# A change to a kernel

A Trainium2 kernel in raw Bass. Each change is traced through the code before it is run; then its result is given, and at the end why.

## The inputs

From the reference program:

~~~python
kernel_name = 'mk_adj_resnorm_d1_adj_64_b69400'
_drawn_inputs = setup_inputs
def setup_inputs(seed: int = 0):
    np.random.seed(seed)
    _w = jnp.asarray
    def _rec_inputs():
        import jax
        import jax.numpy as jnp
        _gk = jax.random.key(seed)
        x = -9.806e-05 + 1 * jax.random.normal(jax.random.fold_in(_gk, 1), (8192, 64), jnp.float32)
        _a = jax.random.bernoulli(jax.random.fold_in(_gk, 2), 0.000488281, (8192, 8192))
        _a = jnp.logical_or(_a, jnp.swapaxes(_a, -1, -2))
        _a = jnp.logical_or(_a, jnp.eye(8192, dtype=bool))
        adj = _a.astype(jnp.int32)
        return x, adj
    x, adj = _rec_inputs()
    def _L0_gnn_setup():
        import jax, jax.numpy as jnp
        import numpy as np
        ALPHA = 0.2
        NEG_BIG = -9000000000000000.0
        key = jax.random.key(seed)
        k1, k2, k3, k4, k5 = jax.random.split(key, 5)
        N, M, F_in, F_out = (8192, 8192, 64, 64)
        item_embs = jax.random.normal(k1, (N, F_in), dtype=jnp.float32)
        entity_embs = jax.random.normal(k2, (M, F_in), dtype=jnp.float32)
        adj = jax.random.randint(k3, (N, M), 0, 2, dtype=jnp.int32)
        W = jax.random.normal(k4, (F_in, F_out), dtype=jnp.float32)
        a = jax.random.normal(k5, (2 * F_out, 1), dtype=jnp.float32)
        return {'item_embs': item_embs, 'entity_embs': entity_embs, 'adj': adj, 'W': W, 'a': a}
    _L0_gnn_all = _L0_gnn_setup()
    _L0_gnn_in = {k: v for k, v in _L0_gnn_all.items() if k in ('entity_embs', 'W', 'a', )}
    del _L0_gnn_all
    return {
        "x": x,
        "adj": adj,
        "L0_gnn_entity_embs": _L0_gnn_in["entity_embs"],
        "L0_gnn_W": _L0_gnn_in["W"],
        "L0_gnn_a": _L0_gnn_in["a"],
    }
def setup_inputs(seed=0):
    import zlib
    import numpy as np
    out = dict(_drawn_inputs(seed))
    spreads = {}
    factors = {}
    for name, (base, spread) in spreads.items():
        noise = np.random.default_rng([zlib.crc32(name.encode()), seed]).standard_normal(out[name].shape)
        drawn = base * np.exp(spread * noise) if base else spread * noise
        out[name] = jnp.asarray(drawn.astype(out[name].dtype))
    for name, factor in factors.items():
        out[name] = (out[name] * factor).astype(out[name].dtype)
    return out
~~~

## The kernel

This version passes the check below. Lines that stand in the diff are not repeated here, as marked.

~~~python
from contextlib import ExitStack
import concourse.bass as bass
from concourse import mybir
ALU = mybir.AluOpType
ACT = mybir.ActivationFunctionType
AX_X = mybir.AxisListType.X
F32 = mybir.dt.float32
BF16 = mybir.dt.bfloat16
I32 = mybir.dt.int32
P = 128
ROWS_PER_SB = 512
RB = ROWS_PER_SB // P
GROUP_COLS = 2048
GT = GROUP_COLS // P
SLOTS = 6
EDGE = 2.0 ** -64
FROM_EDGE = 2.0 ** 64
NO_MAX = -3.0e38
ALPHA = 0.2
# ... lines 20 to 26 stand in the diff
for _kind in ORDER:
    _first = sum(2 if k == "A" else 1 for k, _, _ in ITEMS)
    ITEMS.append((_kind, _first, sum(1 for k, _, _ in ITEMS if k == _kind)))
NI = len(ITEMS)
NA = ORDER.count("A")
ND = ORDER.count("D")
assert 2 * NA + ND == GT and NA % 2 == 0 and ND == RB
A_AT = [i for i, (k, _, _) in enumerate(ITEMS) if k == "A"]
D_AT = [i for i, (k, _, _) in enumerate(ITEMS) if k == "D"]
SPREAD_S_AT, CLEAR_AT = 0, 7
AHEAD = 2
def item_before(kind, nth, back):
    count = NA if kind == "A" else ND
    wrapped = (nth - back) % count
    where = [i for i, (k, _, q) in enumerate(ITEMS) if k == kind and q == wrapped][0]
    return where + NI * ((nth - back) // count)
def build_gat_layer(nc, x, adj, ent, W, a, out):
    N, M = adj.shape
    F = W.shape[0]
    FA = F + 1
    JT = M // P
    G = M // GROUP_COLS
    SB = N // ROWS_PER_SB
    assert W.shape[1] == F and N == SB * ROWS_PER_SB and M == G * GROUP_COLS
    with ExitStack() as ctx:
        def sb_t(name, shape, dt=F32):
            return ctx.enter_context(nc.sbuf_tensor(name, shape, dt))
        def sem(name):
            return ctx.enter_context(nc.semaphore(name))
        adj_in = sb_t("adj_in", [P, RB, GROUP_COLS], I32)
        mask = sb_t("mask", [P, SLOTS, RB, GROUP_COLS], BF16)
        t_row = sb_t("t_row", [P, M], BF16)
        ent_aug = sb_t("ent_aug", [P, JT, FA])
        probs_a = sb_t("probs_a", [P, 2, 2 * ROWS_PER_SB])
        probs_d = sb_t("probs_d", [P, 2, ROWS_PER_SB])
        s_row = sb_t("s_row", [P, 2, ROWS_PER_SB])
        x_sb = sb_t("x_sb", [P, X_BUFS, RB, F])
        t_col = sb_t("t_col", [P, JT])
        t_hi = sb_t("t_hi", [P, JT])
        t_lo = sb_t("t_lo", [P, JT])
        t_below = sb_t("t_below", [P, JT])
        t_ends_part = sb_t("t_ends_part", [P, 2])
        t_ends_col = sb_t("t_ends_col", [2, 1])
        t_ends_diag = sb_t("t_ends_diag", [2, 2])
        t_ends = sb_t("t_ends", [P, 2])
        t_ref = sb_t("t_ref", [P, 1])
        t_least = sb_t("t_least", [P, 1])
        t_shift = sb_t("t_shift", [P, 1])
        ident = sb_t("ident", [P, P])
        ident_bf = sb_t("ident_bf", [P, P], BF16)
        ones = sb_t("ones", [P, P])
        zeros_bf = sb_t("zeros_bf", [P, ROWS_PER_SB], BF16)
        w_in = sb_t("w_in", [F, F])
        w_t = sb_t("w_t", [F, F])
        a_in = sb_t("a_in", [F, 2])
# ... lines 82 to 88 stand in the diff
        t_max = sb_t("t_max", [P, RB])
        top = sb_t("top", [P, RB])
        guard = sb_t("guard", [P, RB])
        v_col = sb_t("v_col", [P, RB])
# ... lines 93 to 99 stand in the diff
        square = sb_t("square", [P, RB, F])
        halves = sb_t("halves", [P, RB, F // 2])
        stat = sb_t("stat", [P, 4, RB])
        minus_half = sb_t("minus_half", [P, RB])
        res = sb_t("res", [P, RB, F])
        z_a = ctx.enter_context(nc.psum_tensor("z_a", [P, 2, 2 * ROWS_PER_SB], F32))
# ... lines 106 to 112 stand in the diff
        consts_made = sem("consts_made")
        setup_pe = sem("setup_pe")
        setup_dve = sem("setup_dve")
        setup_self = sem("setup_self")
        t_diag_made = sem("t_diag_made")
# ... lines 118 to 133 stand in the diff
        z_masked = sem("z_masked")
        probs_made = sem("probs_made")
        probs_used = sem("probs_used")
# ... lines 137 to 143 stand in the diff
        x_tiles = x.rearrange("(s r p) f -> s p r f", r=RB, p=P)
        out_tiles = out.rearrange("(s r p) f -> s p r f", r=RB, p=P)
        scratch = mask[:, SLOTS - 1].bitcast(F32)
        scratch = scratch.rearrange("p r c -> p (r c)")[:, 0:JT * F].rearrange("p (t f) -> p t f", f=F)
        T_SPREADS = JT // RB
        assert (CYCLE * G) % SLOTS == 0 and CYCLE % X_BUFS == 0 and (SB - 4) % CYCLE == 0
        block = ctx.enter_context(nc.Block())
        def pick(tensor, index):
            names = " ".join("abc"[:len(tensor.shape) - 2])
            return tensor[:, bass.ds(index, 1)].rearrange(f"p o {names} -> p (o {names[0]}) {names[1:]}"
                                                          if names else "p o -> p o")
        def wait_apart(engine, *waits):
            values = [(signal, engine.to_reg(value)) for signal, value in waits]
            engine.wait_ge(pool_done, 3)
            for signal, value in values:
                engine.wait_ge(signal, value)
        @block.sync
        def _(sp):
# ... lines 162 to 193 stand in the diff
            nc.gpsimd.memset(minus_half[:], -0.5).then_inc(pool_done, 1)
            pool.wait_ge(pool_done, 2)
            nc.gpsimd.affine_select(out=ident[:], in_=ident[:], compare_op=ALU.not_equal, fill=1.0, base=0,
# ... lines 197 to 239 stand in the diff
                act.wait_ge(t_spread, q + 1)
                nc.scalar.activation(t_row[:, q * ROWS_PER_SB:(q + 1) * ROWS_PER_SB], z_a[:, q % 2, 0:ROWS_PER_SB],
                                     ACT.Copy).then_inc(t_row_made, 1)
            def leaky(s, g, k):
                _, first, nth = ITEMS[k]
                n = s * G + g
                wait_apart(act, (probs_made, n * NI + (NI + item_before("A", nth, 2) + 1)))
                for u in range(2):
                    ins = nc.scalar.activation(z_a[:, nth % 2, u * ROWS_PER_SB:(u + 1) * ROWS_PER_SB],
                                               pick(s_row, s % 2), ACT.Relu,
                                               bias=t_hi[:, bass.ds(g * GT + (first + u), 1)])
                ins.then_inc(z_a_written, 1)
            def exponential(s, g, k):
                kind, first, nth = ITEMS[k]
                n = s * G + g
                wait_apart(act, (z_masked, n * NI + (SLOTS * NI + k + 1)),
                           (probs_used, n * NI + (NI + item_before(kind, nth, 2) + 1)))
                z, probs = (z_a, probs_a) if kind == "A" else (z_d, probs_d)
                for u in range(2 if kind == "A" else 1):
                    cols = slice(u * ROWS_PER_SB, (u + 1) * ROWS_PER_SB)
                    ins = nc.scalar.activation(probs[:, nth % 2, cols], z[:, nth % 2, cols], ACT.Exp,
                                               bias=t_lo[:, bass.ds(g * GT + (first + u), 1)])
                ins.then_inc(probs_made, 1)
            def group(s, g, following=None, next_rows=False):
                for k in range(NI):
                    if ITEMS[k][0] == "A":
                        nxt = [i for i in A_AT if i > k]
                        if nxt:
                            leaky(s, g, nxt[0])
                        elif following is not None:
                            if next_rows:
                                act.wait_ge(s_kept, s + 2)
                            leaky(*following, 0)
                    exponential(s, g, k)
            def elu(s):
# ... lines 275 to 285 stand in the diff
                    group(s, G - 1, (s + 1, 0), next_rows=True)
            act.sem_inc(probs_made, NI)
            act.wait_ge(banks_marked, 1)
            act.wait_ge(s_kept, 1)
            leaky(0, 0, 0)
            superblock(0, first=True)
            with act.Fori(1, SB - 1) as s:
                superblock(s)
            superblock(SB - 1, last=True)
            elu(SB - 1)
        @block.tensor
        def _(pe):
            pe.wait_ge(small_in, 48)
            pe.wait_ge(consts_made, 1)
            pe.transpose(acc[0:F, 0, 0:F], w_in[:], ident[0:F, 0:F]).then_inc(setup_pe, 1)
            pe.wait_ge(setup_dve, 1)
# ... lines 302 to 316 stand in the diff
            mm.then_inc(ent_summed, 1)
            pe.wait_ge(t_row_made, T_SPREADS)
            for half in range(2):
                for b in range(2):
                    pe.matmul(z_a[:, half, b * ROWS_PER_SB:(b + 1) * ROWS_PER_SB], zeros_bf[:, 0:P], zeros_bf[:],
                              start=True, stop=True)
                mm = pe.matmul(z_d[:, half, :], zeros_bf[:, 0:P], zeros_bf[:], start=True, stop=True)
            mm.then_inc(banks_marked, 1)
            def add_mask(s, g, k, parity):
                kind, first, nth = ITEMS[k]
                n = s * G + g
                if kind == "A":
                    pe.wait_ge(z_a_written, n * NA + (nth + 1))
                    banks = [z_a[:, nth % 2, 0:ROWS_PER_SB], z_a[:, nth % 2, ROWS_PER_SB:2 * ROWS_PER_SB]]
                else:
                    pe.wait_ge(z_d_written, n * ND + (nth + 1))
                    banks = [z_d[:, nth % 2, :]]
                slot = pick(mask, n % SLOTS)
                for u, z in enumerate(banks):
                    for r in range(RB):
                        mm = pe.matmul(z[:, r * P:(r + 1) * P], slot[:, r, (first + u) * P:(first + u + 1) * P],
                                       v_diag[:, parity, r * P:(r + 1) * P],
                                       start=False, stop=True, skip_group_check=True)
                mm.then_inc(z_masked, 1)
            def weigh(s, g, k, parity):
                kind, first, nth = ITEMS[k]
                n = s * G + g
                pe.wait_ge(probs_made, n * NI + (NI + k + 1))
                for u in range(2 if kind == "A" else 1):
                    for r in range(RB):
                        c = (u * RB + r) * P
                        lhs = probs_a[:, nth % 2, c:c + P] if kind == "A" else probs_d[:, nth % 2, c:c + P]
# ... lines 349 to 361 stand in the diff
                            add_mask(s, g, k + AHEAD, parity)
                        else:
                            add_mask(s, g + 1, k + AHEAD - NI, parity)
                        weigh(s, g, k, parity)
                for k in range(NI):
                    if k + AHEAD < NI:
# ... lines 368 to 388 stand in the diff
            superblock(SB - 1, 1, last=True)
        @block.vector
        def _(dve):
            nc.vector.memset(ones[:], 1.0).then_inc(setup_self, 1)
            nc.vector.memset(zeros_bf[:], 0.0).then_inc(setup_self, 1)
            nc.vector.memset(ent_aug[:, :, F:FA], 1.0).then_inc(setup_self, 1)
            dve.wait_ge(pool_done, 3)
            nc.vector.tensor_copy(ident_bf[:], ident[:]).then_inc(setup_self, 1)
            dve.wait_ge(setup_self, 4)
            dve.sem_inc(consts_made, 1)
            dve.wait_ge(small_in, 48)
            for c in range(2):
                nc.vector.tensor_scalar(a_rep[:, c, :], ones[0:F, :], a_in[:, c:c + 1], None, ALU.mult
                                        ).then_inc(setup_self, 1)
            dve.wait_ge(setup_pe, 1)
            dve.wait_ge(setup_self, 6)
# ... lines 405 to 416 stand in the diff
            nc.vector.tensor_reduce(t_ends_part[:, 0:1], t_col[:], AX_X, ALU.max)
            dve.wait_ge(setup_self, 8)
# ... lines 419 to 425 stand in the diff
            nc.vector.tensor_copy(t_ends[:], acc[:, 1, 0:2]).then_inc(setup_self, 1)
            dve.wait_ge(setup_self, 9)
# ... lines 428 to 458 stand in the diff
                                               t_max_part[:, r, g:g + 1]).then_inc(max_made, 1)
            def leaky(s, g, nth, fresh=False):
                first = ITEMS[D_AT[nth]][1]
                if not fresh:
                    dve.wait_ge(probs_made, (s * G + g) * NI + (NI + item_before("D", nth, 2) + 1))
                nc.vector.tensor_scalar(z_d[:, nth % 2, :], pick(s_row, s % 2),
                                        t_hi[:, bass.ds(g * GT + first, 1)], 0.0, ALU.add, ALU.max
                                        ).then_inc(z_d_written, 1)
            def chain(signal, rounds_done, steps):
                taken = []
                def then(ins):
                    taken.append(1)
                    assert len(taken) <= steps
# ... lines 472 to 492 stand in the diff
                then(nc.vector.scalar_tensor_tensor(out=top[:], in0=top[:], scalar=t_ref[:], in1=s_col[:],
                                                    op0=ALU.add, op1=ALU.add))
                then(nc.vector.scalar_tensor_tensor(out=guard[:], in0=top[:], scalar=ALPHA, in1=top[:],
                                                    op0=ALU.mult, op1=ALU.max))
                then(nc.vector.scalar_tensor_tensor(out=v_col[:], in0=s_col[:], scalar=ALPHA, in1=guard[:],
                                                    op0=ALU.mult, op1=ALU.subtract))
                then(nc.vector.tensor_scalar(v_col[:], v_col[:], t_shift[:], -1.0, ALU.subtract, ALU.min))
                for r in range(RB):
                    ins = nc.vector.tensor_scalar(pick(v_diag, s % 2)[:, r * P:(r + 1) * P],
# ... lines 502 to 528 stand in the diff
                        make_mask(*made, r)
                    if r < RB - 2:
                        leaky(s, g, r + 2)
                    elif g < G - 1:
                        leaky(s, g + 1, r - (RB - 2))
                    elif not last:
                        leaky(s + 1, 0, r - (RB - 2))
                    if made:
                        find_max(*made, r)
                    for stage in extra.get((g, r), []):
                        stage()
            def superblock(s, phase, first=False, ahead=2):
                following = (phase + 1) % CYCLE
                extra = {}
                def at(g, r, stage):
                    extra.setdefault((g, r), []).append(stage)
# ... lines 545 to 551 stand in the diff
                    if g < G - 1:
                        made = (s + 1, following, g + 1) if ahead else None
                    else:
                        made = (s + 2, (phase + 2) % CYCLE, 0) if ahead > 1 else None
                    if first and g == 0:
                        group(s, g, (s + 1, following, 0), extra)
                        for r in range(RB):
                            make_mask(*made, r)
# ... lines 560 to 570 stand in the diff
                leaky(0, 0, nth, fresh=True)
            superblock(0, 0, first=True)
            with dve.Fori(1, SB - 3, CYCLE) as s:
                for c in range(CYCLE):
                    superblock(s + c, (1 + c) % CYCLE)
            superblock(SB - 3, (SB - 3) % CYCLE)
            superblock(SB - 2, (SB - 2) % CYCLE, ahead=1)
            superblock(SB - 1, (SB - 1) % CYCLE, ahead=0)
            take_sums(SB - 1)
def kernel(**inputs):
    import numpy as _np
    import concourse.bacc as _bacc
    from concourse.bass_utils import run_bass_kernel_spmd as _run
    names = ["x", "adj", "L0_gnn_entity_embs", "L0_gnn_W", "L0_gnn_a"]
    nc = _bacc.Bacc("TRN2", target_bir_lowering=False, num_devices=1)
    arrays, args = {}, []
    for name in names:
        v = _np.ascontiguousarray(inputs[name])
        arrays[f"in_{name}"] = v
        args.append(nc.dram_tensor(f"in_{name}", v.shape, mybir.dt.from_np(v.dtype), kind="ExternalInput").ap())
    out = nc.dram_tensor("out", inputs["x"].shape, F32, kind="ExternalOutput").ap()
    build_gat_layer(nc, *args, out)
    return _run(nc, [arrays], core_ids=[0]).results[0]["out"]
~~~

## The check

Each version is built for the chip and then run in the instruction-level simulator with its race detector on. The run must end, and the outputs must be finite and agree with the reference within bounds. A version can fail by a data race, a semaphore race, a deadlock, NaN or inf, wrong values, a read of memory that it has not written, or a refusal by the build. The simulator fills memory that was never written with NaN and refuses most reads of bytes that still belong to an earlier tile.

## Change 1, to the kernel above

~~~diff
--- before.py
+++ after.py
@@ -20,7 +20,6 @@
 EPS = 1e-5
 LEAD = 5
 X_BUFS = 3
-FINISH_STEPS = 24
 CYCLE = 3
 ORDER = "ADADAADADA"
 ITEMS = []
@@ -82,7 +81,10 @@
         a_rep = sb_t("a_rep", [F, 2, P])
         wa = sb_t("wa", [P, 2, F])
         ent_sum = sb_t("ent_sum", [P, FA])
-        diag = sb_t("diag", [P, 2, ROWS_PER_SB])
+        t_diag = probs_a[:, 1, :].rearrange("p (b c) -> p b c", b=2)
+        s_diag = sb_t("s_diag", [P, ROWS_PER_SB])
+        s_hi = sb_t("s_hi", [P, RB])
+        inv_den = sb_t("inv_den", [P, RB])
         v_diag = sb_t("v_diag", [P, 2, ROWS_PER_SB], BF16)
         s_col = sb_t("s_col", [P, RB])
         t_max_part = sb_t("t_max_part", [P, RB, G])
@@ -93,7 +95,6 @@
         no_edge = sb_t("no_edge", [P, 3, RB])
         dot_junk = sb_t("dot_junk", [P, RB, F])
         sums = sb_t("sums", [P, RB, FA])
-        inv_den = sb_t("inv_den", [P, RB])
         h = sb_t("h", [P, RB, F])
         h_neg = sb_t("h_neg", [P, RB, F])
         y = sb_t("y", [P, RB, F])
@@ -106,7 +107,7 @@
         z_d = ctx.enter_context(nc.psum_tensor("z_d", [P, 2, ROWS_PER_SB], F32))
         acc = ctx.enter_context(nc.psum_tensor("acc", [P, 2, 512], F32))
         small_in = sem("small_in")
-        ent_in = sem("ent_in")
+        ent_in = [sem(f"ent_in{half}") for half in range(2)]
         x_in = sem("x_in")
         adj_arrived = [sem(f"adj_arrived{r}") for r in range(RB)]
         pool_done = sem("pool_done")
@@ -118,16 +119,15 @@
         t_spread = sem("t_spread")
         t_row_made = sem("t_row_made")
         ent_summed = sem("ent_summed")
+        ent_kept = sem("ent_kept")
         banks_marked = sem("banks_marked")
         mask_made = sem("mask_made")
         max_made = sem("max_made")
         guard_made = sem("guard_made")
         s_spread = sem("s_spread")
         s_kept = sem("s_kept")
-        s_made = sem("s_made")
         s_diag_made = sem("s_diag_made")
         guard_step = sem("guard_step")
-        sums_step = sem("sums_step")
         finish_step = sem("finish_step")
         z_a_written = sem("z_a_written")
         z_d_written = sem("z_d_written")
@@ -137,7 +137,12 @@
         acc_done = sem("acc_done")
         acc_taken = sem("acc_taken")
         h_made = sem("h_made")
-        h_used = sem("h_used")
+        sums_made = sem("sums_made")
+        sums_used = sem("sums_used")
+        s_step = sem("s_step")
+        h_step = sem("h_step")
+        wa_made = sem("wa_made")
+        t_below_made = sem("t_below_made")
         elu_made = sem("elu_made")
         res_made = sem("res_made")
         out_done = sem("out_done")
@@ -162,32 +167,39 @@
             sp.dma_start(w_in[:], W).then_inc(small_in, 16)
             for c in range(2):
                 sp.dma_start(a_in[:, c:c + 1], a[c * F:(c + 1) * F, :]).then_inc(small_in, 16)
-            sp.dma_start(ent_aug[:, :, 0:F], ent.rearrange("(t p) f -> p t f", p=P)).then_inc(ent_in, 16)
-            def load_group(s, g, fresh=False):
+            for half in range(2):
+                tiles = slice(half * JT // 2, (half + 1) * JT // 2)
+                sp.dma_start(ent_aug[:, tiles, 0:F],
+                             ent.rearrange("(t p) f -> p t f", p=P)[:, tiles]).then_inc(ent_in[half], 16)
+            def load_group(s, g, free=None):
                 n = s * G + g
                 for r in range(RB):
-                    if not fresh:
-                        sp.wait_ge(max_made, n * RB + (r + 1 - RB))
+                    if free is not None:
+                        sp.wait_ge(free, n * RB + (r + 1 - RB))
                     sp.dma_start(adj_in[:, r, :],
                                  adj[bass.ds((s * RB + r) * P, P), bass.ds(g * GROUP_COLS, GROUP_COLS)]
                                  ).then_inc(adj_arrived[r], 16)
             def load_x(s):
                 sp.dma_start(pick(x_sb, s % X_BUFS), x_tiles[bass.ds(s, 1)].rearrange("o p r f -> p (o r) f")
                              ).then_inc(x_in, 16)
-            load_group(0, 0, fresh=True)
+            load_group(0, 0)
             sp.dma_start(x_sb[:, 0], x_tiles[0]).then_inc(x_in, 16)
             with sp.Fori(1, G) as g:
-                load_group(0, g)
-            with sp.Fori(1, X_BUFS) as s:
-                with sp.Fori(0, G) as g:
-                    load_group(s, g)
-                wait_apart(sp, (x_in, s * 16))
-                load_x(s)
+                load_group(0, g, free=mask_made)
+            load_group(1, 0, free=mask_made)
+            sp.wait_ge(x_in, 16)
+            sp.dma_start(x_sb[:, 1], x_tiles[1]).then_inc(x_in, 16)
+            with sp.Fori(1, G) as g:
+                load_group(1, g, free=max_made)
+            sp.wait_ge(x_in, 32)
+            sp.dma_start(x_sb[:, 2], x_tiles[2]).then_inc(x_in, 16)
+            with sp.Fori(0, G) as g:
+                load_group(2, g, free=max_made)
             with sp.Fori(X_BUFS, SB) as s:
-                with sp.Fori(0, G) as g:
-                    load_group(s, g)
                 wait_apart(sp, (x_in, s * 16), (res_made, s - (X_BUFS - 1)))
                 load_x(s)
+                with sp.Fori(0, G) as g:
+                    load_group(s, g, free=max_made)
         @block.gpsimd
         def _(pool):
             nc.gpsimd.memset(ident[:], 0.0).then_inc(pool_done, 1)
@@ -197,43 +209,84 @@
                                     pattern=[[-1, P]], channel_multiplier=1).then_inc(pool_done, 1)
             def spread(column):
                 return column.rearrange("p (r o) -> p r o", o=1).broadcast_to([P, RB, F])
-            pool.sem_inc(h_used, 1)
-            with pool.Fori(0, SB) as s:
+            def stretch(columns, width):
+                return columns.rearrange("p (r o) -> p r o", o=1).broadcast_to([P, RB, width])
+            def chain(signal, rounds_done, steps):
                 taken = []
                 def then(ins):
                     taken.append(1)
-                    assert len(taken) <= FINISH_STEPS
-                    ins.then_inc(finish_step, 1)
-                    wait_apart(pool, (finish_step, s * FINISH_STEPS + len(taken)))
-                def add_up(source):
-                    width = F // 2
-                    while width >= 1:
-                        then(nc.gpsimd.tensor_tensor(halves[:, :, 0:width], source[:, :, 0:width],
-                                                     source[:, :, width:2 * width], ALU.add))
-                        source, width = halves, width // 2
+                    assert len(taken) <= steps
+                    ins.then_inc(signal, 1)
+                    wait_apart(pool, (signal, rounds_done * steps + len(taken)))
+                return then
+            def add_up(then, source):
+                width = F // 2
+                while width >= 1:
+                    then(nc.gpsimd.tensor_tensor(halves[:, :, 0:width], source[:, :, 0:width],
+                                                 source[:, :, width:2 * width], ALU.add))
+                    source, width = halves, width // 2
+            def make_diag(to, columns):
+                return nc.gpsimd.tensor_tensor(to.rearrange("p (r c) -> p r c", r=RB),
+                                               ident[:].rearrange("p (o c) -> p o c", o=1).broadcast_to([P, RB, P]),
+                                               stretch(columns, P), ALU.mult)
+            def make_s(s):
+                then = chain(s_step, s, 8)
+                wait_apart(pool, (x_in, s * 16 + 16), (guard_made, s + 1), (s_spread, s + 1))
+                then(nc.gpsimd.tensor_tensor(square[:], pick(x_sb, s % X_BUFS), wa[:, 0:1, :].broadcast_to([P, RB, F]),
+                                             ALU.mult))
+                add_up(then, square)
+                nc.gpsimd.tensor_scalar(s_col[:], halves[:, :, 0], 1.0, None, ALU.mult)
+                then(nc.gpsimd.tensor_scalar(s_hi[:], halves[:, :, 0], 1.0 - ALPHA, None, ALU.mult))
+                make_diag(s_diag[:], s_hi[:]).then_inc(s_diag_made, 1)
+            def make_h(s):
+                then = chain(h_step, s, 2)
+                wait_apart(pool, (sums_made, s + 1))
+                then(nc.gpsimd.tensor_tensor(h[:], sums[:, :, 0:F], stretch(inv_den[:], F), ALU.mult))
+                pool.sem_inc(sums_used, 1)
+                then(nc.gpsimd.tensor_tensor(h[:], h[:], pick(x_sb, s % X_BUFS), ALU.add))
+                nc.gpsimd.tensor_scalar(h_neg[:], h[:], 0.0, None, ALU.min).then_inc(h_made, 1)
+            def finish(s):
+                then = chain(finish_step, s, 24)
                 mean, var, half, rstd = (stat[:, q, :] for q in range(4))
-                wait_apart(pool, (h_made, s + 1))
                 then(nc.gpsimd.tensor_scalar(y[:], h[:], 0.0, -1.0, ALU.max, ALU.add))
                 then(nc.gpsimd.tensor_tensor(y[:], y[:], pick(x_sb, s % X_BUFS), ALU.add))
                 pool.wait_ge(elu_made, s + 1)
                 then(nc.gpsimd.tensor_tensor(y[:], y[:], h_neg[:], ALU.add))
-                add_up(y)
+                add_up(then, y)
                 then(nc.gpsimd.tensor_scalar(mean, halves[:, :, 0], 1.0 / F, None, ALU.mult))
-                then(nc.gpsimd.tensor_tensor(y[:], y[:], spread(mean), ALU.subtract))
+                then(nc.gpsimd.tensor_tensor(y[:], y[:], stretch(mean, F), ALU.subtract))
                 then(nc.gpsimd.tensor_tensor(square[:], y[:], y[:], ALU.mult))
-                add_up(square)
+                add_up(then, square)
                 then(nc.gpsimd.tensor_scalar(var, halves[:, :, 0], 1.0 / F, EPS, ALU.mult, ALU.add))
                 then(nc.gpsimd.tensor_tensor(rstd, var, minus_half[:], ALU.pow))
                 then(nc.gpsimd.tensor_tensor(half, rstd, rstd, ALU.mult))
                 then(nc.gpsimd.tensor_tensor(half, half, var, ALU.mult))
                 then(nc.gpsimd.tensor_scalar(half, half, -0.5, 1.5, ALU.mult, ALU.add))
                 then(nc.gpsimd.tensor_tensor(rstd, half, rstd, ALU.mult))
-                nc.gpsimd.tensor_tensor(res[:], y[:], spread(rstd), ALU.mult).then_inc(res_made, 1)
+                nc.gpsimd.tensor_tensor(res[:], y[:], stretch(rstd, F), ALU.mult).then_inc(res_made, 1)
                 pool.wait_ge(res_made, s + 1)
-                pool.sem_inc(h_used, 1)
                 pool.dma_start(out_tiles[bass.ds(s, 1)].rearrange("o p r f -> p (o r) f"),
                                res[:]).then_inc(out_done, 16)
                 pool.wait_ge(out_done, s * 16 + 16)
+            pool.sem_inc(guard_made, 1)
+            pool.sem_inc(s_spread, 1)
+            pool.sem_inc(sums_used, 1)
+            pool.wait_ge(wa_made, 1)
+            make_s(0)
+            for q in range(T_SPREADS):
+                if q == 0:
+                    pool.wait_ge(t_below_made, 1)
+                if q >= 2:
+                    pool.wait_ge(t_spread, q - 1)
+                make_diag(t_diag[:, q % 2, :], t_below[:, RB * q:RB * q + RB]).then_inc(t_diag_made, 1)
+            make_s(1)
+            with pool.Fori(0, SB - 2) as s:
+                make_h(s)
+                make_s(s + 2)
+                finish(s)
+            for s in range(SB - 2, SB):
+                make_h(s)
+                finish(s)
         @block.scalar
         def _(act):
             for q in range(T_SPREADS):
@@ -275,11 +328,10 @@
                 act.wait_ge(h_made, s + 1)
                 nc.scalar.activation(h_neg[:], h_neg[:], ACT.Exp).then_inc(elu_made, 1)
             def superblock(s, first=False, last=False):
-                group(s, 0, (s, 1))
+                with act.Fori(0, G - 1) as g:
+                    group(s, g, (s, g + 1))
                 if not first:
                     elu(s - 1)
-                with act.Fori(1, G - 1) as g:
-                    group(s, g, (s, g + 1))
                 if last:
                     group(s, G - 1)
                 else:
@@ -302,15 +354,15 @@
             for c in range(2):
                 mm = pe.matmul(acc[:, 0, c * F:(c + 1) * F], a_rep[:, c, :], w_t[:], start=True, stop=True)
             mm.then_inc(setup_pe, 1)
-            pe.wait_ge(setup_dve, 4)
+            pe.wait_ge(setup_dve, 5)
             pe.transpose(acc[0:2, 1, 0:P], t_ends_part[:], ident[:]).then_inc(setup_pe, 1)
-            pe.wait_ge(setup_dve, 6)
+            pe.wait_ge(setup_dve, 7)
             pe.matmul(acc[:, 1, 0:2], ones[0:2, :], t_ends_diag[:], start=True, stop=True).then_inc(setup_pe, 1)
             for q in range(T_SPREADS):
                 pe.wait_ge(t_diag_made, q + 1)
                 if q >= 2:
                     pe.wait_ge(t_row_made, q - 1)
-                pe.matmul(z_a[:, q % 2, 0:ROWS_PER_SB], ones[:], diag[:, q % 2, :], start=True, stop=True
+                pe.matmul(z_a[:, q % 2, 0:ROWS_PER_SB], ones[:], t_diag[:, q % 2, :], start=True, stop=True
                           ).then_inc(t_spread, 1)
             for t in range(JT):
                 mm = pe.matmul(acc[:, 0, 0:FA], ones[:], ent_aug[:, t, :], start=(t == 0), stop=(t == JT - 1))
@@ -349,13 +401,15 @@
                         mm = pe.matmul(acc[:, parity, r * FA:(r + 1) * FA], lhs, pick(ent_aug, g * GT + (first + u)),
                                        start=False, stop=True, skip_group_check=True)
                 mm.then_inc(probs_used, 1)
-            def spread_s(s, parity):
+            def spread_s(s, parity, fresh=False):
                 pe.wait_ge(s_diag_made, s + 1)
-                pe.matmul(acc[:, parity, :], ones[:], diag[:, 0, :], start=True, stop=True).then_inc(s_spread, 1)
+                if not fresh:
+                    pe.wait_ge(acc_taken, s - 1)
+                pe.matmul(acc[:, parity, :], ones[:], s_diag[:], start=True, stop=True).then_inc(s_spread, 1)
             def clear_acc(s, parity):
                 pe.wait_ge(s_kept, s + 1)
                 pe.matmul(acc[:, parity, 0:RB * FA], zeros_bf[:, 0:P], zeros_bf[:, 0:RB * FA], start=True, stop=True)
-            def superblock(s, parity, last=False):
+            def superblock(s, parity, first=False, last=False):
                 with pe.Fori(0, G - 1) as g:
                     for k in range(NI):
                         if k + AHEAD < NI:
@@ -368,21 +422,22 @@
                         add_mask(s, G - 1, k + AHEAD, parity)
                     elif not last:
                         if k + AHEAD == NI:
-                            pe.wait_ge(guard_made, s + 2)
+                            pe.wait_ge(guard_made, s + 3)
                         add_mask(s + 1, 0, k + AHEAD - NI, 1 - parity)
                     weigh(s, G - 1, k, parity)
                     if not last and k == SPREAD_S_AT:
-                        spread_s(s + 1, 1 - parity)
+                        spread_s(s + 1, 1 - parity, fresh=first)
                     if not last and k == CLEAR_AT:
                         clear_acc(s + 1, 1 - parity)
             pe.sem_inc(z_masked, SLOTS * NI)
             pe.sem_inc(probs_used, NI)
-            spread_s(0, 0)
+            pe.wait_ge(ent_kept, 1)
+            spread_s(0, 0, fresh=True)
             clear_acc(0, 0)
-            pe.wait_ge(guard_made, 1)
+            pe.wait_ge(guard_made, 2)
             for k in range(AHEAD):
                 add_mask(0, 0, k, 0)
-            superblock(0, 0)
+            superblock(0, 0, first=True)
             with pe.Fori(1, SB - 1, 2) as s:
                 superblock(s, 1)
                 superblock(s + 1, 0)
@@ -405,12 +460,16 @@
             nc.vector.tensor_copy(w_t[:], acc[0:F, 0, 0:F]).then_inc(setup_dve, 1)
             dve.wait_ge(setup_pe, 2)
             nc.vector.tensor_copy(wa[:].rearrange("p c f -> p (c f)"), acc[:, 0, 0:2 * F]).then_inc(setup_dve, 1)
-            dve.wait_ge(ent_in, 16)
             dve.wait_ge(setup_dve, 2)
-            nc.vector.tensor_tensor(scratch, ent_aug[:, :, 0:F],
-                                    wa[:, 1:2, :].broadcast_to([P, JT, F]), ALU.mult).then_inc(setup_dve, 1)
-            dve.wait_ge(setup_dve, 3)
-            nc.vector.tensor_reduce(t_col[:], scratch, AX_X, ALU.add).then_inc(setup_self, 1)
+            dve.sem_inc(wa_made, 1)
+            for half in range(2):
+                tiles = slice(half * JT // 2, (half + 1) * JT // 2)
+                dve.wait_ge(ent_in[half], 16)
+                nc.vector.tensor_tensor(scratch[:, tiles], ent_aug[:, tiles, 0:F],
+                                        wa[:, 1:2, :].broadcast_to([P, JT // 2, F]), ALU.mult).then_inc(setup_dve, 1)
+                dve.wait_ge(setup_dve, 3 + half)
+                ins = nc.vector.tensor_reduce(t_col[:, tiles], scratch[:, tiles], AX_X, ALU.add)
+            ins.then_inc(setup_self, 1)
             dve.wait_ge(setup_self, 7)
             nc.vector.tensor_scalar(t_hi[:], t_col[:], 1.0 - ALPHA, None, ALU.mult)
             nc.vector.tensor_scalar(t_below[:], t_col[:], -1.0, None, ALU.mult).then_inc(setup_self, 1)
@@ -419,7 +478,7 @@
             nc.vector.tensor_reduce(t_ends_part[:, 1:2], t_below[:], AX_X, ALU.max).then_inc(setup_dve, 1)
             dve.wait_ge(setup_pe, 3)
             nc.vector.tensor_reduce(t_ends_col[:], acc[0:2, 1, 0:P], AX_X, ALU.max).then_inc(setup_dve, 1)
-            dve.wait_ge(setup_dve, 5)
+            dve.wait_ge(setup_dve, 6)
             nc.vector.tensor_scalar(t_ends_diag[:], ident[0:2, 0:2], t_ends_col[:], None, ALU.mult
                                     ).then_inc(setup_dve, 1)
             dve.wait_ge(setup_pe, 4)
@@ -428,31 +487,27 @@
             nc.vector.tensor_scalar(t_ref[:], t_ends[:, 0:1], 1.0, None, ALU.add)
             nc.vector.tensor_scalar(t_shift[:], t_ends[:, 1:2], ALPHA, 1.0, ALU.mult, ALU.add).then_inc(setup_self, 1)
             dve.wait_ge(setup_self, 10)
-            nc.vector.tensor_scalar(t_below[:], t_col[:], t_ref[:], None, ALU.subtract).then_inc(setup_self, 1)
+            nc.vector.tensor_scalar(t_below[:], t_col[:], t_ref[:], None, ALU.subtract).then_inc(t_below_made, 1)
             nc.vector.tensor_scalar(t_lo[:], t_col[:], ALPHA, t_shift[:], ALU.mult, ALU.add)
             nc.vector.tensor_tensor(t_least[:], t_ends[:, 1:2], t_ref[:], ALU.add).then_inc(setup_self, 1)
+            dve.wait_ge(setup_self, 11)
+            nc.vector.tensor_scalar(t_least[:], t_least[:], -EDGE, None, ALU.mult).then_inc(setup_self, 1)
             dve.wait_ge(setup_self, 12)
-            nc.vector.tensor_scalar(t_least[:], t_least[:], -EDGE, None, ALU.mult).then_inc(setup_self, 1)
-            for q in range(T_SPREADS):
-                if q >= 2:
-                    dve.wait_ge(t_spread, q - 1)
-                for c in range(RB):
-                    ins = nc.vector.tensor_scalar(diag[:, q % 2, c * P:(c + 1) * P], ident[:],
-                                                  t_below[:, RB * q + c:RB * q + c + 1], None, ALU.mult)
-                ins.then_inc(t_diag_made, 1)
-            dve.wait_ge(ent_summed, 1)
-            nc.vector.tensor_copy(ent_sum[:], acc[:, 0, 0:FA]).then_inc(setup_self, 1)
-            dve.wait_ge(setup_self, 14)
-            dve.wait_ge(t_row_made, T_SPREADS)
-            def make_mask(s, phase, g, r):
+            def make_mask(s, phase, g, r, fresh=False):
                 n = s * G + g
                 dve.wait_ge(adj_arrived[r], n * 16 + 16)
-                dve.wait_ge(z_masked, n * NI + NI)
+                if not fresh:
+                    dve.wait_ge(z_masked, n * NI + NI)
                 nc.vector.tensor_scalar(mask[:, (phase * G + g) % SLOTS, r, :], adj_in[:, r, :], 0.0, EDGE,
                                         ALU.is_le, ALU.max).then_inc(mask_made, 1)
-            def find_max(s, phase, g, r):
+            def find_max(s, phase, g, r, fresh=False):
                 wait_apart(dve, (mask_made, (s * G + g) * RB + (r + 1)))
-                spent = adj_in[:, r, :].bitcast(BF16)[:, 0:GROUP_COLS]
+                spent = adj_in[:, r, :]
+                if fresh:
+                    spent = probs_a[:, 0, :] if r % 2 == 0 else probs_d[:].rearrange("p b c -> p (b c)")
+                    if g * RB + r >= 2:
+                        dve.wait_ge(max_made, g * RB + r - 1)
+                spent = spent.bitcast(BF16)[:, 0:GROUP_COLS]
                 nc.vector.tensor_tensor_reduce(spent, mask[:, (phase * G + g) % SLOTS, r, :],
                                                t_row[:, g * GROUP_COLS:(g + 1) * GROUP_COLS],
                                                1.0, NO_MAX, ALU.mult, ALU.max,
@@ -472,21 +527,10 @@
                     ins.then_inc(signal, 1)
                     dve.wait_ge(signal, rounds_done * steps + len(taken))
                 return then
-            def make_s(s, phase):
-                wait_apart(dve, (x_in, s * 16 + 16))
-                xs = x_sb[:, phase % X_BUFS]
-                for r in range(RB):
-                    ins = nc.vector.tensor_tensor_reduce(dot_junk[:, r, :], xs[:, r, :], wa[:, 0, :], 1.0, 0.0,
-                                                         ALU.mult, ALU.add, s_col[:, r:r + 1])
-                ins.then_inc(s_made, 1)
-                dve.wait_ge(s_made, s + 1)
-                for r in range(RB):
-                    ins = nc.vector.tensor_scalar(diag[:, 0, r * P:(r + 1) * P], ident[:], s_col[:, r:r + 1],
-                                                  1.0 - ALPHA, ALU.mult, ALU.mult)
-                ins.then_inc(s_diag_made, 1)
             def make_guard(s):
                 then = chain(guard_step, s, 6)
                 dve.wait_ge(max_made, s * (G * RB) + G * RB)
+                dve.wait_ge(s_diag_made, s + 1)
                 then(nc.vector.tensor_reduce(t_max[:], t_max_part[:], AX_X, ALU.max))
                 nc.vector.tensor_scalar(pick(no_edge, s % 3), t_max[:], -0.5, None, ALU.is_lt)
                 then(nc.vector.tensor_scalar(top[:], t_max[:], t_least[:], FROM_EDGE, ALU.max, ALU.mult))
@@ -502,27 +546,20 @@
                                                   ident_bf[:], v_col[:, r:r + 1], FROM_EDGE, ALU.mult, ALU.mult)
                 ins.then_inc(guard_made, 1)
             def keep_s(s):
-                dve.wait_ge(s_spread, s + 1)
+                dve.wait_ge(s_spread, s + 2)
                 nc.vector.tensor_copy(pick(s_row, s % 2), pick(acc, s % 2)).then_inc(s_kept, 1)
                 dve.wait_ge(s_kept, s + 1)
             def take_sums(s):
-                then = chain(sums_step, s, 2)
-                xs = pick(x_sb, s % X_BUFS)
                 ne = pick(no_edge, s % 3)
                 acc_rb = pick(acc, s % 2)[:, 0:RB * FA].rearrange("p (r f) -> p r f", r=RB)
                 dve.wait_ge(probs_used, s * (G * NI) + (G * NI + NI))
+                dve.wait_ge(sums_used, s + 1)
                 for r in range(RB):
                     ins = nc.vector.scalar_tensor_tensor(out=sums[:, r, :], in0=ent_sum[:], scalar=ne[:, r:r + 1],
                                                          in1=acc_rb[:, r, :], op0=ALU.mult, op1=ALU.add)
                 ins.then_inc(acc_taken, 1)
                 dve.wait_ge(acc_taken, s + 1)
-                then(nc.vector.reciprocal(inv_den[:], sums[:, :, F]))
-                dve.wait_ge(h_used, s + 1)
-                for r in range(RB):
-                    ins = nc.vector.scalar_tensor_tensor(out=h[:, r, :], in0=sums[:, r, 0:F], scalar=inv_den[:, r:r + 1],
-                                                         in1=xs[:, r, :], op0=ALU.mult, op1=ALU.add)
-                then(ins)
-                nc.vector.tensor_scalar(h_neg[:], h[:], 0.0, None, ALU.min).then_inc(h_made, 1)
+                nc.vector.reciprocal(inv_den[:], sums[:, :, F]).then_inc(sums_made, 1)
             def group(s, g, made, extra, last=False):
                 for r in range(RB):
                     if made:
@@ -545,7 +582,6 @@
                 if not first:
                     at(0, 1, lambda: take_sums(s - 1))
                 if ahead:
-                    at(2, 1, lambda: make_s(s + 1, following))
                     at(2, 3, lambda: make_guard(s + 1))
                     at(3, 1, lambda: keep_s(s + 1))
                 for g in range(G):
@@ -560,11 +596,18 @@
                             find_max(*made, r)
                     else:
                         group(s, g, made, extra, last=not ahead)
+            for r in range(RB):
+                make_mask(0, 0, 0, r, fresh=True)
             for g in range(G):
+                dve.wait_ge(t_row_made, (g + 1) * T_SPREADS // G)
                 for r in range(RB):
-                    make_mask(0, 0, g, r)
-                    find_max(0, 0, g, r)
-            make_s(0, 0)
+                    if g + 1 < G:
+                        make_mask(0, 0, g + 1, r, fresh=True)
+                    find_max(0, 0, g, r, fresh=True)
+            dve.wait_ge(ent_summed, 1)
+            nc.vector.tensor_copy(ent_sum[:], acc[:, 0, 0:FA]).then_inc(setup_self, 1)
+            dve.wait_ge(setup_self, 13)
+            dve.sem_inc(ent_kept, 1)
             make_guard(0)
             keep_s(0)
             for nth in range(2):
~~~

### Trace

1. Hunks in order.
 - Constants: `FINISH_STEPS` goes.
 - Tensors: `diag` goes. `t_diag` is a view of `probs_a[:, 1]`, and `s_diag` and `s_hi` are new. `inv_den` moves.
 - Semaphores: `ent_in` becomes a pair. `ent_kept`, `sums_made`, `sums_used`, `s_step`, `h_step`, `wa_made` and `t_below_made` come; `s_made`, `sums_step` and `h_used` go.
 - SP: `ent` is loaded in halves, early groups are gated by `mask_made`, and `load_x(s)` precedes the group loads of s.
 - Pool: takes over s, its diagonal, the t diagonals and h.
 - ACT: `elu(s - 1)` moves behind groups 0..2.
 - PE: `setup_dve` counts shift, `t_diag`/`s_diag` are operands, `acc_taken` and `ent_kept` waits come, `guard_made` is offset by one.
 - DVE: halved setup, `fresh` masks and maxima, shorter `take_sums`, `make_s` gone.
 Sizes: G=4, SB=16, RB=4, NI=10, T_SPREADS=16.

2. Space and shapes. `diag` frees 4096 bytes per partition; `s_diag` and `s_hi` take 2064, so use falls. `probs_a[:, 1, :]` is 1024 fp32, viewed as [P,2,512], which fits. In the fresh find, `probs_a[:, 0, :]` and flattened `probs_d` are 1024 fp32 each, bitcast to 2048 bf16, as `spent` needs. Every new Pool operand is SBUF, and `sums` and `inv_den` are SBUF copies. The Trainium skill bars GpSimd from PSUM, and none is touched.

3. Setup counts. `setup_dve`: w_t 1, wa 2, products 3 and 4, `t_ends_part` 5, `t_ends_col` 6, `t_ends_diag` 7. PE waits 5 and 7, DVE waits 3, 4 and 6, so they agree. `setup_self`: `t_col` 7, `t_below` 8, `t_ends` 9, `t_shift` 10, `t_least` 11, scaled 12, `ent_sum` 13. The waits 11, 12 and 13 match. The first half's `t_col` reduce has no increment, but the second follows on the FIFO vector queue and carries 7.

4. Chain lengths. `make_s`: 1 product, 6 halvings (32 down to 1), `s_hi`, making 8 of 8. `make_h`: 2 of 2. `finish`: 3+6+3+6+6=24. A short chain would stall round 1; none is short.

5. Who fills `s_col` before the guard? Pool writes `s_col`, then `s_hi` with a completed wait, then `make_diag(...).then_inc(s_diag_made, 1)`. DVE has `dve.wait_ge(s_diag_made, s + 1)`. Each Q7 core handles its own partitions in order, so `s_col` has landed by then. Overwriting: `make_s(s)` waits `guard_made` s+1, which with the preset 1 means guards 0..s-1 are done; `s_spread` s+1 likewise frees `s_diag`. For s=0 the presets suffice.

6. Can DVE's or PE's increment stand in for a preset? `make_guard(0)` and `spread_s(0)` both wait for `s_diag_made` 1, which Pool gives after its presets. PE's `guard_made` 2 therefore means preset plus guard 0, and at s=14 the wait 17 means preset plus 16 guards. No ambiguity.

7. t diagonals. `t_below` is rewritten with `t_below_made`, which Pool awaits at q=0. For q=2, `t_spread` 1 means the matmul on slot 0 is done; q=15 needs 14. Ident is ready because `make_s(0)` goes through `wait_apart` with `pool_done` 3. Does a later `probs_a[:, 1]` write collide? ACT has waited `t_spread` up to 16 in its own t_row loop before any exponential, so that half is free.

8. Fresh maxima write `probs_a[:, 0]` and `probs_d` alternately. Index i=g*4+r≥2 waits `max_made` i-1, so use i-2 is done. The first exponential needs `z_masked` beyond the preset 60, hence `add_mask`, hence `guard_made` 2, hence `max_made` 16. Ordered. `t_row`: g waits 4(g+1) spreads of 512 columns, exactly 2048(g+1).

9. Is `adj_in` reloaded too early? n=1, r=0 waits `mask_made` 1; n=4 waits 13..16, group 3's masks. Those maxima no longer touch `adj_in`. n=5 waits `max_made` 17..20, the finds of n=4 that overwrite it. The dropped `z_masked` wait for n=0..3 asked at most 40 against preset 60, and slots 0..3 are unused before; scratch is slot 5, first overwritten at n=5 by DVE after its own reduces.

10. The `acc` banks. The entity sum in bank 0 is copied before `dve.sem_inc(ent_kept, 1)`, which PE awaits before `spread_s(0)`. For s≥2, `spread_s(s)` waits `acc_taken` s-1, meaning `take_sums(s-2)`, the same parity, is finished. `spread_s(1)` writes bank 1, whose `t_ends` read ended in setup. `keep_s(s)` waits `s_spread` s+2, matching the offset.

11. h and sums. `take_sums(s)` waits `sums_used` s+1: preset plus `make_h` 0..s-1, each incremented after the waited product has read both `sums` and `inv_den`. `sums_made` sits on the reciprocal, itself after `acc_taken` s+1. `h_neg` is rewritten only after `finish(s-1)` waited `elu_made`. `square` and `halves` are shared by Pool stages whose readers are waited for in the chains. `x_sb` slot s%3 is reloaded on `res_made` s-2, the finish of s-3.

12. Does the later elu deadlock? Middle trip, s=5: DVE at superblock 5, (3,0) needs adj (7,0). SP first does `load_x(7)`, waiting `res_made` 5, i.e. `finish(4)`, which waits elu(4), run by ACT after groups 0..2 of superblock 5. Those need D items of groups 0..2, issued by DVE by (2,1), and PE's look-ahead into group 3 needs only A item 0, issued by ACT at k=9, and D item 0, issued at (2,2). Thus ACT reaches elu(4). It needs `make_h(4)`, fed by `take_sums(4)` at (0,1).
 Before `finish(4)` Pool runs `make_s(6)`: x(6) needs `finish(3)`, `guard_made` 7 is guard 5, `s_spread` 7 is spread 5, all from superblock 4. DVE's guard 6 at (2,3) needs just that `make_s(6)`. The cycle does not close.

13. First and last trips. Pool's `make_s(0)` needs x(0), issued without a gate, and `wa_made`, raised before `t_col`; `make_s(1)` needs x(1), behind masks of groups 0..3, and guard 0. `make_s(2)` follows `make_h(0)`, in time for guard 2 in superblock 1. `make_s(15)` runs at s=13; then `make_h` and `finish` for 14 and 15, with ACT's elu(14) and elu(15). SP's s=3 waits `res_made` 1, elu(0) in superblock 1. All end.

14. Values. `s_hi` carries 1-ALPHA as the old diagonal did; column blocks follow `RB * q + c` through the r dimension; h is sums times reciprocal plus x. The halving sum changes only fp32 rounding. `v_diag` reuse still follows `take_sums(s-1)`, which waited all weighs of the previous superblock.

15. Forecast: no fault follows from the printed lines. The riskiest new access is the early-made s diagonal's spread into an `acc` bank still to be drained, closed by `pe.wait_ge(acc_taken, s - 1)`. What remains is the builder's view of the new Pool broadcasts and the elided lines. The version is expected to pass.

Verdict before the run: it passes the check (chance of passing: 86 in 100).

### Result

The version passed the check.

## Why change 1 passed

A near version failed with a data race:

~~~text
RaceCondition: Single-core race (core 0)
WRITE(probs_a) without proper synchronization with prior op WRITE(probs_a) which is DVE instruction #31, but this WRITE is only synchronized with DVE instructions through #27.
[cut]
~~~

From that version to this one:

~~~diff
--- before.py
+++ after.py
@@ -503,5 +503,10 @@
             def find_max(s, phase, g, r, fresh=False):
                 wait_apart(dve, (mask_made, (s * G + g) * RB + (r + 1)))
-                spent = (probs_a[:, 0, :] if fresh else adj_in[:, r, :]).bitcast(BF16)[:, 0:GROUP_COLS]
+                spent = adj_in[:, r, :]
+                if fresh:
+                    spent = probs_a[:, 0, :] if r % 2 == 0 else probs_d[:].rearrange("p b c -> p (b c)")
+                    if g * RB + r >= 2:
+                        dve.wait_ge(max_made, g * RB + r - 1)
+                spent = spent.bitcast(BF16)[:, 0:GROUP_COLS]
                 nc.vector.tensor_tensor_reduce(spent, mask[:, (phase * G + g) % SLOTS, r, :],
                                                t_row[:, g * GROUP_COLS:(g + 1) * GROUP_COLS],
~~~

The most fragile place is the junk output of the fresh maxima. The change moves it out of `adj_in`, so that SP may reload on `mask_made`, and puts it into parts of the probability buffers that nothing else uses during setup (`probs_a[:, 1]` holds `t_diag`).

The near version sent every fresh find to `probs_a[:, 0, :]`. Its message names a WRITE(probs_a) against a prior WRITE(probs_a), DVE instruction #31, with synchronization only through #27. Counting the printed vector instructions from 1, #31 is the first fresh find and #27 is the mask of row 1, which the second fresh find waits for, so the two writes are successive fresh finds. No wait printed before that write covers the previous find: the one on `mask_made` covers a mask.

This version alternates `probs_a[:, 0, :]` (even r) with `probs_d` (odd r). For index i = g*4+r of at least 2 it waits `max_made` at i-1, which means finds 0 to i-2 have completed, and i-2 is the previous user of the same buffer. The rule comes from the message: queue order on the vector engine does not count as synchronization for two writes of the same bytes; a wait on the earlier one's semaphore does.

The later handover to the exponentials is ordered by guard 0, which waits for 16 maxima. Junk overwritten by junk would likely leave results unharmed on a chip (not run).

The trace in hindsight. The forecast was right. Step 8 decided it: it recounts the two alternating buffers and the wait at i-1, which is exactly what the near version lacked.

One false statement, in step 12: guard 6 "needs just that `make_s(6)`". The code also has `dve.wait_ge(max_made, s * (G * RB) + G * RB)`, which is 112 for s=6. Those finds are issued earlier on the same queue, the last one (group 3, row 3 of superblock 6) at (2,3) of superblock 5, just before the guard, so no cycle closes.

Step 15 ranked the `acc` bank spread as riskiest, while the run of the near version shows the `probs_a` scratch. Its doubt about the Pool broadcasts is settled for build and simulator only.

To carry over. When a vector instruction's junk output moves into a shared scratch buffer, check that each repeated write waits for the completion of the previous writer of those same bytes, even on one queue, and that the buffer's real user is ordered behind the last one.
